# A change to a kernel

A Trainium2 kernel in raw Bass for eight cores. Each change is traced through the code before it is run; then its result is given, and at the end why.

## The inputs

From the reference program:

~~~python
kernel_name = 'mk_sandwich_d1_jaxref_1024_b5df21'
~~~

The reference program's inputs, by name, type and shape, before any split over the cores:

~~~text
L0_attn_x: float32 [4, 4096, 1024]
L0_attn_w_qkv: float32 [3072, 1024]
L0_attn_b_qkv: float32 [3072]
L0_attn_w_out: float32 [1024, 1024]
L0_attn_b_out: float32 [1024]
L0_attn_omega: float32 [2, 16, 64, 32]
L0_attn_quad_nodes: float32 [2]
L0_attn_quad_weights: float32 [2]
L0_ffn_rail_maker: float32 [4, 64, 16, 16]
L0_ffn_rail_up_proj: float32 [4, 64, 64, 16]
L0_ffn_w_cproj: float32 [1024, 16384]
~~~

## The kernel

This version passes the check below. Parts that the changes do not touch are left out, as marked.

~~~python
import numpy as np
from collections import Counter
from contextlib import ExitStack
import concourse.bass as bass
import concourse.mybir as mybir
from concourse.bass_utils import run_bass_kernel_spmd
F32 = mybir.dt.float32
BF16 = mybir.dt.bfloat16
AF = mybir.ActivationFunctionType
ALU = mybir.AluOpType
AP = bass.AP
B, T, DM = 4, 4096, 1024
NOWN = 2048
DB = 8
EPS = 1e-5
E20 = float(np.exp(np.float32(20.0)))
EM20 = float(np.exp(np.float32(-20.0)))
INV_SQRT32 = float(np.float32(1.0) / np.float32(np.sqrt(np.float32(32.0))))
NSCALE = float(2.0 ** 20)
LN_NS_HALF = float(10.0 * np.log(2.0))
NB, NC = 16, 8
# ... lines 22 to 29 left out
SEMS = (
    "din", "deye", "dcst", "dcs2", "dwk0", "dwk1", "dwv0", "dwv1", "dwq", "dwo", "drt", "dbf", "dlo",
    "dxl0", "dxl1", "dxa0", "dxa1", "dao0", "dao1", "dai0", "dai1", "dxt0", "dxt1", "dx10", "dx11", "dl3",
    "dwc00", "dwc01", "dwc10", "dwc11", "dlt", "dxr0", "dxr1", "dxr2", "dxr3", "dout",
    "v_sv", "a_sv", "v_ini", "a_hi", "v_lo", "v_cst", "v_st1", "a_rs1", "v_lnx", "p_tx", "v_tx", "a_tx",
    "p_k", "a_zk", "a_sqk", "p_nk", "v_nk", "a_rnk", "p_mk", "v_znk", "a_fk", "v_fk",
    "p_tk", "v_tk", "p_q", "a_zq", "a_sqq", "p_nq", "v_nq", "a_rnq", "p_bq", "v_znq", "p_mq",
# ... lines 37 to 43 stand in the diff
    if b < 0:
        return []
# ... lines 46 to 53 left out
    own, inner, z_in = NC <= b < NB, a >= NC, z >= NC
    if b == NB - 1:
# ... lines 56 to 60 left out
    if b == NB:
# ... lines 62 to 101 left out
    if b + 1 < NB:
# ... lines 103 to 107 left out
    if b + 1 < NB:
# ... lines 109 to 114 left out
def f_order(b):
    a = b - 1
# ... lines 117 to 123 stand in the diff
    if b == 1:
        return [("KS", 0, 0)]
    if b == NC:
# ... lines 127 to 133 stand in the diff
        o += [("NK", b, 0), ("MK", b, 0), ("MK", b, 1), ("NK", b, 1)]
    elif own:
        o += [("NK", b, 0), ("MK", b, 0), ("MK", b, 1)]
# ... lines 137 to 148 stand in the diff
P_USE = [u for b in range(-1, NB + 1) for u in p_order(b)]
# ... lines 150 to 155 stand in the diff
    return 4 * b + j + 1
def nk_count(b, h):
# ... lines 158 to 162 left out
def build_nc():
    nc = bass.Bass("TRN2", target_bir_lowering=False)
    def dram_in(name, shape):
        return nc.dram_tensor(name, list(shape), F32, kind="ExternalInput")
    x_own = dram_in("x_own", (NOWN, DM))
    x_carry = dram_in("x_carry", (NOWN, DM))
# ... lines 169 to 175 stand in the diff
    rmt = dram_in("rmt", (16, 4096))
    rut = dram_in("rut", (16, 16384))
    wcT = dram_in("wcT", (16384, DM))
    c_eye = dram_in("c_eye", (128, 128))
    c_sel2 = dram_in("c_sel2", (128, 2))
    c_tri = dram_in("c_tri", (128, 128))
    c_diagmask = dram_in("c_diagmask", (128, 128))
    c_selN = dram_in("c_selN", (128, 256))
    c_selT = dram_in("c_selT", (128, 1024))
    y_out = nc.dram_tensor("y_out", [NOWN, DM], F32, kind="ExternalOutput")
    x1_dr = nc.dram_tensor("x1_dr", [NOWN, DM], F32)
    ao_dr = nc.dram_tensor("ao_dr", [NOWN, DM], F32)
    ln3_dr = nc.dram_tensor("ln3_dr", [4 * 128, DM], BF16)
    es = ExitStack()
    with es:
        def sb(n, shp, dt):
            return es.enter_context(nc.sbuf_tensor(n, list(shp), dt))
# ... lines 193 to 195 left out
        selN_bf = sb("selN_bf", (128, 256), BF16)
        sel2_bf = sb("sel2_bf", (128, 2), BF16)
# ... lines 198 to 205 stand in the diff
        cscale_sb = sb("cscale_sb", (128, 1), F32)
        qnw_sb = sb("qnw_sb", (128, 6), F32)
# ... lines 208 to 224 left out
        dnm = sb("dnm", (128, 12), F32)
        nrmK = sb("nrmK", (128, 32), F32)
        rnK = sb("rnK", (128, 32), F32)
        es_rmt = ExitStack()
# ... lines 229 to 234 stand in the diff
        with nc.psum_tensor("psS", [128, 512], F32) as psS, \
             nc.psum_tensor("psX", [128, 1024], F32) as psX, \
             nc.psum_tensor("psF0", [128, 512], F32) as psF0, \
             nc.psum_tensor("psF1", [128, 512], F32) as psF1, \
             nc.psum_tensor("psP0", [128, 512], F32) as psP0, \
             nc.psum_tensor("psP1", [128, 512], F32) as psP1, \
             nc.psum_tensor("psP2", [128, 512], F32) as psP2:
            psF, psP = [psF0, psF1], [psP0, psP1, psP2]
        with nc.psum_tensor("ps_below", [128, 5 * 512], F32), \
             nc.psum_tensor("psPt0", [128, 1024], BF16) as psPt0, \
# ... lines 245 to 250 stand in the diff
        def sba(n, shp, dt):
            return es_attn.enter_context(nc.sbuf_tensor(n, list(shp), dt))
        wk_bf = sba("wk_bf", (128, DB * 1024), BF16)
        wv_bf = sba("wv_bf", (128, DB * 1024), BF16)
        wq_bf = sba("wq_bf", (128, DB * 1024), BF16)
        wout_bf = sba("wout_bf", (128, DB * 1024), BF16)
        with nc.sbuf_tensor("qf_last", [128, 2048], BF16) as qf_last:
            pass
        xl = [sba("xl0", (128, DM), F32), sba("xl1", (128, DM), F32)]
        lnx = [sba("lnx0", (128, DM), BF16), sba("lnx1", (128, DM), BF16)]
        xT = [sba("xT0", (128, 2048), BF16)]
        with nc.sbuf_tensor("ao2", [128, 512], F32) as ao2, \
             nc.sbuf_tensor("ao3", [128, 512], F32) as ao3:
            pass
        xT += [sba("xT1", (128, 2048), BF16)]
# ... lines 266 to 274 left out
        def sbo(n, shp, dt):
            return es_own.enter_context(nc.sbuf_tensor(n, list(shp), dt))
# ... lines 277 to 284 left out
        ctx = [sbo("ctx0", (128, DM), BF16), sbo("ctx1", (128, DM), BF16)]
        ctxT = [sbo("ctxT0", (128, DM), BF16), sbo("ctxT1", (128, DM), BF16)]
        Am = sbo("Am", (128, 2 * 1024), BF16)
        ao = [sbo("ao0", (128, 512), F32), sbo("ao1", (128, 512), F32), ao2, ao3]
        stg = sbo("stg", (128, DM), BF16)
        def x_buf(b, tt):
            return xt[tt] if b == 1 else xl[tt]
        def q_feat(a):
            return qf if a < NB - 1 else qf_last
        def o_buf(a, j):
            return ao[j] if a == NB - 1 else ao[j % 2]
# ... lines 296 to 304 stand in the diff
        wcb = [wc0, sb("wc1", (128, 8 * 1024), BF16)]
        l3 += [sb("l3_%d" % i, (128, 4 * 1024), BF16) for i in range(2, 4)]
# ... lines 307 to 309 left out
        def tensor_program(t):
# ... lines 311 to 320 left out
            def f_bank(use, freed, count):
                assert F_USE[n["F"]] == use
                n["F"] += 1
                k = F_BANK[use]
                if k in heldF:
                    t.wait_ge(S[heldF[k][0]], heldF[k][1])
                heldF[k] = (freed, count)
                return psF[k]
            def turn(bank, src):
                for db in range(DB):
                    m = t.transpose(psPt[bank][:, db * 128:(db + 1) * 128],
                                    src[:, db * 128:(db + 1) * 128], eye_bf[:, :])
                return m
            def tx(b, tt):
                freed = ("v_tx", 2 * b + tt + 1) if b <= NC + 1 else ("a_tx", 2 * (b - NC - 2) + tt + 1)
                k = p_bank(("TX", b, tt), *freed)
                t.wait_ge(S["v_lnx"], 2 * b + tt + 1)
                turn(k, lnx[tt]).then_inc(S["p_tx"], 1)
            def tk(a, c):
                k = p_bank(("TK", a, c), "v_tk", 2 * (a - NC) + c + 1)
                t.wait_ge(S["v_fk"], fk_count(a, 1))
# ... lines 342 to 348 stand in the diff
                t.wait_ge(S["v_lt"], k + 1)
                turn(bank, lnt[k % 2]).then_inc(S["p_tl"], 1)
            def proj(k, w, b, i, jj):
                for db in range(DB):
                    c = db * 1024 + (2 * i + jj) * 128
                    m = t.matmul(psP[k][:, jj * 256:(jj + 1) * 256], w[:, c:c + 128],
                                 AP(xT[b % 2], db * 128, [[2048, 128], [1024, 2], [1, 128]]),
                                 start=(db == 0), stop=(db == DB - 1))
# ... lines 357 to 380 left out
            def proj_v(b, j, part):
                oh, tt = j // 2, j % 2
                if part == 0:
# ... lines 384 to 400 stand in the diff
                for hf in halves:
                    for tt in range(2):
                        for q in range(4):
                            sc, c = (4 * hf + q) * 256 + tt * 128, 16 * hf + 8 * tt + 2 * q
                            m = t.matmul(ps[:, c:c + 2], sq[:, sc:sc + 128], sel2_bf[:, :],
                                         start=True, stop=True)
                m.then_inc(S["p_nk"], 1)
            def om_k(b, u):
                h, tt = u // 2, u % 2
                ps = f_bank(("MK", b, u), "v_znk", k_count(b, u))
                t.wait_ge(S["a_zk"], k_count(b, 2 * h + 1))
                for q in range(4):
                    jb = 4 * h + q
                    m = t.matmul(ps[:, q * 128:(q + 1) * 128],
# ... lines 415 to 417 left out
            def norm_q(b):
                ps = f_bank(("NQ", b, 0), "v_nq", b - NC + 1)
# ... lines 420 to 432 left out
            def spread_q(a, i):
                ps = f_bank(("BQ", a, i), "v_znq", 4 * (a - NC) + i + 1)
                t.wait_ge(S["a_rnq"], a - NC + 1)
                spread(ps, rnQ, i).then_inc(S["p_bq"], 1)
# ... lines 437 to 443 left out
            def om_q(a, i):
                ps = f_bank(("MQ", a, i), "a_fq", 4 * (a - NC) + i + 1)
                t.wait_ge(S["v_znq"], 4 * (a - NC) + i + 1)
                om(ps, znQ, i).then_inc(S["p_mq"], 1)
# ... lines 448 to 462 left out
            def key_sums(a, c, chunks):
                n["ks"] += 1
                ps = f_bank(("KS", a, c), "v_ks", n["ks"])
                t.wait_ge(S["v_fk"], fk_count(a, 1))
                for p in range(8):
                    for cc in chunks:
                        kc = cc * 1024 + p * 128
                        m = t.matmul(ps[:, p:p + 1], kT[a % 2][:, kc:kc + 128], onec[:, :],
                                     start=(cc == chunks[0]), stop=(cc == chunks[-1]))
                m.then_inc(S["p_ks"], 1)
            def scores(a, c, h):
# ... lines 474 to 479 stand in the diff
                    s0 = (4 * h + pp) * 256 + c * 128
                    k0 = c * 1024 + (4 * h + pp) * 128
                    for hh in range(2):
                        kw = {} if hh == 0 else {"tile_position": (64, 0)}
                        m = t.matmul(psX[:, hh * 512 + pp * 128:hh * 512 + pp * 128 + 128],
# ... lines 485 to 488 left out
            def context(a, c, g):
                u = 6 * (a - NC) + 3 * c + g
                ps = psP[p_bank(("C", a, 3 * c + g), "v_ctx", u + 1)]
# ... lines 492 to 494 left out
                h0, h1 = HEADS[g]
                for p in range(h0 // 2, h1 // 2):
                    o = (2 * p - h0) * 65
                    t.matmul(ps[:, o:o + 130], q_feat(a)[:, p * 256 + c * 128:p * 256 + c * 128 + 128],
                             AP(S_sb, p * 132, [[1056, 128], [66, 2], [1, 65]]), start=True, stop=False)
                    for e in range(2):
                        ca = (p // 4) * 1024 + e * 512 + (p % 4) * 128
                        vc = c * 1056 + (2 * p + e) * 66
                        m = t.matmul(ps[:, o + 65 * e:o + 65 * e + 65], Am[:, ca:ca + 128],
                                     va[a % 2][:, vc:vc + 65], start=False, stop=(e == 1))
                m.then_inc(S["p_c"], 1)
            def outp(a, j, part):
                tt, oh = j // 2, j % 2
                if part == 0:
# ... lines 509 to 522 stand in the diff
                    t.wait_ge(S["v_rb"], r)
                else:
                    t.wait_ge(S["drt"], 32)
                for q in range(8):
                    for rg in range(4):
                        fc = (r * 8 + q) * 4 + rg
                        hr = (fc // 32) * 64 + 2 * (fc % 32)
                        m = t.matmul(psX[rg * 32:(rg + 1) * 32, q * 128:(q + 1) * 128],
                                     rmt_bf[0:16, hr * 16:hr * 16 + 32],
                                     rut_bf[0:16, hr * 64:hr * 64 + 128],
# ... lines 533 to 538 stand in the diff
            for i in range(2):
                proj_k(0, i, 0)
# ... lines 541 to 589 left out
            for b in range(2, NC):
# ... lines 591 to 599 left out
                proj_v(b, 0, 1)
                om_k(b, 1)
# ... lines 602 to 607 stand in the diff
                tx(b + 1, 0)
                proj_v(b, 2, 1)
# ... lines 610 to 831 left out
            def rails_batch(k):
# ... lines 833 to 835 left out
                ps = psZ
                if k == 0:
                    ps = psB
                    t.wait_ge(S["dlt"], 16 * 4)
                    t.wait_ge(S["v_A"], 4 * NC)
# ... lines 841 to 846 stand in the diff
                    t.wait_ge(S["a_o"], 4 * NC)
                else:
                    t.wait_ge(S["a_ge"], k)
                t.wait_ge(S["a_tl"], n["tl"])
                for rg in range(4):
                    m = t.matmul(ps[:, rg * 512:(rg + 1) * 512],
# ... lines 853 to 858 left out
            def late_tl(k):
                t.wait_ge(S["a_ge"], n["ra"])
                t.wait_ge(S["v_lt"], k + 1)
                turn(0, lnt[k % 2]).then_inc(S["p_tl"], 1)
# ... lines 863 to 904 left out
        def vector_program(v):
            def stats(dst, src, slot):
                v.bn_stats(st6[:, 12 * slot:12 * slot + 6], src[:, 0:512])
                v.bn_stats(st6[:, 12 * slot + 6:12 * slot + 12], src[:, 512:1024])
                v.drain()
# ... lines 910 to 916 left out
            def ln1_apply(b, tt):
# ... lines 918 to 920 left out
                v.tensor_scalar(lnx[tt][:, :], x_buf(b, tt)[:, :], mv1[:, 2 * tt:2 * tt + 1],
                                rs1[:, 2 + tt:3 + tt], op0=ALU.subtract,
                                op1=ALU.mult).then_inc(S["v_lnx"], 1)
            def tx(b, tt):
                v.wait_ge(S["p_tx"], 2 * b + tt + 1)
                if b >= 2:
                    v.wait_ge(S["p_v"], v_count(b - 2, 3))
                v.tensor_copy(xT[b % 2][:, tt * 1024:tt * 1024 + 1024],
# ... lines 929 to 935 left out
            def tc(a, c):
# ... lines 937 to 942 stand in the diff
                v.wait_ge(S["p_nk"], nk_count(b, h))
                v.tensor_scalar(nrmK[:, c], psF[F_BANK["NK", b, h]][:, c],
                                1e-24, NSCALE, op0=ALU.max, op1=ALU.mult).then_inc(S["v_nk"], 1)
            def norm_q(b):
                v.wait_ge(S["p_nq"], b - NC + 1)
                v.tensor_scalar(nrmQ[:, :], psF[F_BANK["NQ", b, 0]][:, 0:256], 1e-24, NSCALE,
                                op0=ALU.max, op1=ALU.mult).then_inc(S["v_nq"], 1)
            def zn_k(b, u):
# ... lines 951 to 956 left out
                v.tensor_tensor(AP(pk, tt * 512, [[1024, 128], [64, 8], [1, 64]]),
                                AP(psF[F_BANK["MK", b, u]], 0, [[512, 128], [64, 8], [1, 64]]),
                                AP(rnK, 16 * h + 8 * tt, [[32, 128], [1, 8], [0, 64]]),
                                op=ALU.mult).then_inc(S["v_znk"], 1)
            def zn_q(a, i):
# ... lines 962 to 965 left out
                v.tensor_tensor(znQ[:, (i % 2) * 512:(i % 2) * 512 + 512], zQ[:, i * 512:i * 512 + 512],
                                psF[F_BANK["BQ", a, i]][:, :], op=ALU.mult).then_inc(S["v_znq"], 1)
            def feat_k(b, h):
# ... lines 969 to 973 left out
                v.drain()
                v.tensor_tensor(AP(kT[b % 2], h * 512, [[2048, 128], [1024, 2], [1, 512]]),
                                AP(sK, 0, [[1024, 128], [512, 2], [1, 512]]),
                                AP(eK, 0, [[1024, 128], [512, 2], [1, 512]]),
                                op=ALU.mult).then_inc(S["v_fk"], 1)
            def feat_q(a, i):
# ... lines 980 to 985 left out
                v.drain()
                v.tensor_tensor(q_feat(a)[:, i * 512:i * 512 + 512], s, e,
                                op=ALU.mult).then_inc(S["v_fq"], 1)
            def key_sums(a, c, k):
                v.wait_ge(S["p_ks"], k)
                v.tensor_tensor(kc_run[:, :], kc_run[:, :], psF[F_BANK["KS", a, c]][:, 0:8], op=ALU.add)
                v.drain()
# ... lines 993 to 995 left out
            def mask(a, c, h):
# ... lines 997 to 1000 left out
                v.tensor_tensor(AP(Am, h * 1024, [[2048, 128], [128, 8], [1, 128]]),
                                AP(psX, 0, [[1024, 128], [128, 8], [1, 128]]),
                                AP(tri_bf, 0, [[128, 128], [0, 8], [1, 128]]),
                                op=ALU.mult).then_inc(S["v_A"], 1)
            def context(a, c, g):
                u = 6 * (a - NC) + 3 * c + g
                h0, h1 = HEADS[g]
                nh = h1 - h0
                ps = psP[P_BANK["C", a, 3 * c + g]]
# ... lines 1010 to 1012 left out
                v.tensor_scalar(dnm[:, 0:nh], AP(ps, 64, [[512, 128], [65, nh]]), 1e-6, None, op0=ALU.max)
# ... lines 1014 to 1019 stand in the diff
                                op=ALU.mult).then_inc(S["v_ctx"], 1)
            def o_stats(a, j):
                hh, oh = 4 * (a - NC) + j, j % 2
                k = hh // 2
                v.wait_ge(S["a_o"], hh + 1)
                if oh == 0 and k:
                    v.drain()
                v.bn_stats(st2[:, 6 * oh:6 * oh + 6], o_buf(a, j)[:, :]).then_inc(S["v_sh"], 1)
                if oh:
                    v.drain()
                    v.bn_aggr(mv2[:, 2 * k:2 * k + 2], st2[:, 0:12]).then_inc(S["v_s2"], 1)
            def out_resid(k):
# ... lines 1032 to 1035 left out
                v.scalar_tensor_tensor(xt[r][:, :], ai[r][:, :], rs2[:, NT + k:NT + k + 1], xt[r][:, :],
                                       op0=ALU.mult, op1=ALU.add).then_inc(S["v_x1"], 1)
                v.tensor_tensor(cm2[:, k:k + 1], mv2[:, 2 * k:2 * k + 1], rs2[:, NT + k:NT + k + 1],
                                op=ALU.mult)
            def out_stats(k):
                v.drain()
                stats(mv3[:, 2 * (k % 2):2 * (k % 2) + 2], xt[k % 2], k % 2).then_inc(S["v_s3"], 1)
            def out_norm(k):
# ... lines 1044 to 1047 left out
                v.tensor_scalar(lnt[tt][:, :], xt[k % 2][:, :], mv3[:, 2 * tt:2 * tt + 1],
                                rs3[:, 2 + tt:3 + tt], op0=ALU.subtract,
                                op1=ALU.mult).then_inc(S["v_lt"], 1)
            def rails_build(r):
                v.wait_ge(S["p_rb"], r + 1)
                v.tensor_tensor(AP(railsM, r * 1024, [[4096, 128], [128, 8], [1, 128]]),
# ... lines 1054 to 1064 stand in the diff
            ln1_stats(0, 1)
            ln1_apply(0, 0)
# ... lines 1067 to 1075 left out
            v.drain()
            v.tensor_scalar(small_f[:, 3:6], small_f[:, 0:3], 2.0, 1e-18, op0=ALU.mult,
                            op1=ALU.max)
            v.tensor_scalar(svecs[:, 3:6], qnw_sb[:, 0:3], -1.0, None, op0=ALU.mult)
            v.tensor_scalar(small_f[:, 6:9], qnw_sb[:, 3:6], 0.0, 1e-18, op0=ALU.max,
                            op1=ALU.max).then_inc(S["v_sv"], 1)
            tx(1, 0)
# ... lines 1083 to 1089 stand in the diff
            v.drain()
            v.tensor_scalar(svecs[:, 9:12], svecs[:, 6:9], cscale_sb[:, 0:1], None,
                            op0=ALU.mult).then_inc(S["v_cst"], 1)
# ... lines 1093 to 1115 left out
            tx(2, 1)
            feat_k(1, 1)
# ... lines 1118 to 1123 stand in the diff
                zn_k(b, 0)
                zn_k(b, 1)
                ln1_apply(b + 1, 0)
# ... lines 1127 to 1132 stand in the diff
                zn_k(b, 2)
                zn_k(b, 3)
# ... lines 1135 to 1288 left out
            def add_x1(tile, h0, h1):
                r = tile % 4
                c = tile * 1024
                v.wait_ge(S["a_ap"], tile + 1 if tile < NT - 1 else tile + h0 // 512 + 1)
                v.wait_ge(S["dxr%d" % r], 16 * (tile // 4 + 1))
                v.tensor_tensor(oacc[:, c + h0:c + h1], oacc[:, c + h0:c + h1], x1t[r][:, h0:h1],
                                op=ALU.add).then_inc(S["v_fin"], 1)
            def last_stats(tile):
                r = tile % 4
                v.drain()
                stats(mvf[:, 2 * r:2 * r + 2], oacc[:, tile * 1024:(tile + 1) * 1024],
                      tile % 2).then_inc(S["v_sf"], 1)
            def last_bias4(tb):
                v.wait_ge(S["a_rf"], tb + 1)
                v.tensor_tensor(smf[:, 0:4], AP(mvf, 0, [[8, 128], [2, 4]]), rsf[:, 4:8], op=ALU.mult)
                v.drain()
                v.scalar_tensor_tensor(rsf[:, 8:12], smf[:, 0:4], -1.0, cm2[:, 4 * tb:4 * tb + 4],
                                       op0=ALU.mult, op1=ALU.subtract).then_inc(S["v_nmf"], 4)
            def last_bias(tile):
                r = tile % 4
                v.wait_ge(S["a_rf"], 3 + r + 1)
                v.scalar_tensor_tensor(rsf[:, 8 + r:9 + r], smf[:, 4 + r:5 + r], rsf[:, 4 + r:5 + r],
                                       cm2[:, tile:tile + 1], op0=ALU.mult,
                                       op1=ALU.subtract).then_inc(S["v_nmf"], 1)
            for T in range(NSTR * 4):
# ... lines 1314 to 1317 left out
                if T // 4 == LAST:
# ... lines 1319 to 1324 left out
                    v.drain()
                    v.tensor_scalar(smf[:, 4 + r:5 + r], smf[:, r:r + 1], -1.0 / DM, None,
                                    op0=ALU.mult).then_inc(S["v_sm"], 1)
# ... lines 1328 to 1361 left out
        def scalar_program(a_):
            a = a_
            def rstd(ready, count, var, tmp, out, done, eps=EPS):
                a.wait_ge(S[ready], count)
                a.activation(tmp, var, AF.Ln, bias=EPS)
                a.drain()
# ... lines 1368 to 1376 left out
            def tx(b, tt):
                a.wait_ge(S["p_tx"], 2 * b + tt + 1)
                if b - 2 == NC:
                    a.wait_ge(S["p_v"], 4 * (b - 2) + 4)
# ... lines 1381 to 1394 left out
            def square_k(b, j):
                a.drain()
# ... lines 1397 to 1402 left out
            def square_q(b, j):
                a.drain()
# ... lines 1405 to 1407 left out
            def inv_k(b, h, halves):
# ... lines 1409 to 1411 left out
                a.drain()
                a.activation(rnK[:, c], nrmK[:, c], AF.Exp, scale=-0.5,
                             bias=cst_b[:, 2:3]).then_inc(S["a_rnk"], 1)
            def inv_q(b):
                a.wait_ge(S["v_nq"], b - NC + 1)
                a.activation(nrmQ[:, :], nrmQ[:, :], AF.Ln)
                a.drain()
# ... lines 1419 to 1430 left out
            def feat_q(q, i):
# ... lines 1432 to 1436 left out
                ps = psF[F_BANK["MQ", q, i]]
# ... lines 1438 to 1440 left out
            def evict_v(b, j):
                oh, tt = j // 2, j % 2
                a.wait_ge(S["p_v"], v_count(b, j))
# ... lines 1444 to 1454 left out
            def evict_o(q, j):
                hh, oh = 4 * (q - NC) + j, j % 2
                a.wait_ge(S["p_o"], hh + 1)
                if hh >= 2 and hh < 4 * NC - 2:
                    a.wait_ge(S["v_sh"], hh - 1)
                    a.wait_ge(S["dao%d" % oh], 16 * (hh // 2))
                a.copy(o_buf(q, j)[:, :], psP[P_BANK["O", q, j]][:, :]).then_inc(S["a_o"], 1)
# ... lines 1462 to 1468 left out
            def rstd3_two(k):
                a.wait_ge(S["v_s3"], k + 2)
                a.activation(rs3[:, 0:2], AP(mv3, 1, [[4, 128], [2, 2]]), AF.Ln, bias=EPS)
                a.drain()
                a.activation(rs3[:, 2:4], rs3[:, 0:2], AF.Exp, scale=-0.5).then_inc(S["a_r3"], 2)
            def tl(k):
                a.wait_ge(S["p_tl"], k + 1)
                if k < 4:
                    if k:
                        a.wait_ge(S["dl3"], 16 * k)
                    a.copy(stg[:, :], psPt[P_BANK["TL", 0, k]][:, :]).then_inc(S["a_tl"], 1)
                else:
                    bank = P_BANK["TL", 0, k] if k < NA else 0
                    if k == 4:
                        a.wait_ge(S["p_v"], 4 * NB)
                    a.copy(l3[k // 4][:, (k % 4) * 1024:(k % 4) * 1024 + 1024],
                           psPt[bank][:, :]).then_inc(S["a_tl"], 1)
            def gelu(k):
# ... lines 1487 to 1493 left out
                ps = psZ if k else psB
                a.activation(hb[st % 3][:, b * 2048:b * 2048 + 1024], ps[:, 0:1024],
                             AF.Gelu)
                a.activation(hb[st % 3][:, b * 2048 + 1024:(b + 1) * 2048], ps[:, 1024:2048],
                             AF.Gelu).then_inc(S["a_ge"], 1)
            a.wait_ge(S["v_ini"], 1)
# ... lines 1500 to 1506 stand in the diff
            square_k(0, 0)
            a.wait_ge(S["v_sv"], 1)
            a.activation(small_f[:, 9:12], small_f[:, 3:6], AF.Ln)
            a.drain()
            a.activation(svecs[:, 0:3], small_f[:, 9:12], AF.Exp, scale=0.5)
            a.activation(small_f[:, 3:6], small_f[:, 6:9], AF.Ln)
            a.drain()
# ... lines 1514 to 1685 left out
            def last_rstd4(tb):
                a.wait_ge(S["v_sf"], 4 * tb + 4)
                a.activation(rsf[:, 0:4], AP(mvf, 1, [[8, 128], [2, 4]]), AF.Ln, bias=EPS)
                a.drain()
                a.activation(rsf[:, 4:8], rsf[:, 0:4], AF.Exp, scale=-0.5).then_inc(S["a_rf"], 1)
            def last_rstd(tile):
# ... lines 1692 to 1695 left out
                a.drain()
                a.activation(rsf[:, r:r + 1], smf[:, 8 + r:9 + r], AF.Ln, bias=EPS, scale=1.0 / DM)
                a.drain()
                a.activation(rsf[:, 4 + r:5 + r], rsf[:, r:r + 1], AF.Exp,
                             scale=-0.5).then_inc(S["a_rf"], 1)
            def last_apply(tile, h0, h1):
# ... lines 1702 to 1704 left out
                a.activation(acc, acc, AF.Identity, bias=rsf[:, 8 + r:9 + r],
                             scale=rsf[:, 4 + r:5 + r]).then_inc(S["a_ap"], 1)
# ... lines 1707 to 1727 left out
        def tok(dr, k):
            return AP(dr, k * 128 * DM, [[DM, 128], [1, DM]])
        def sync_program(s):
            for tt in range(2):
                s.dma_start(xl[tt][:, :], tok(x_carry, tt)).then_inc(S["dxl%d" % tt], 16)
            for sbuf, dr in ((qnw_sb, qnw_col), (bqkv_sb, bqkv_c), (cscale_sb, cscale)):
                s.dma_start(sbuf[:, :], dr[:, :]).then_inc(S["din"], 16)
            def x_load(b, tt):
                s.wait_ge(S["v_lnx"], 2 * ((b - 1) if b > 2 else 0) + tt + 1)
                src = tok(x_carry, 2 * b + tt) if b < NC else tok(x_own, 2 * (b - NC) + tt)
                s.dma_start(xl[tt][:, :], src).then_inc(S["dxl%d" % tt], 16)
            def spill(a, j):
                hh, oh = 4 * (a - NC) + j, j % 2
# ... lines 1741 to 1753 stand in the diff
                    spill(b - 2, 3)
# ... lines 1755 to 1760 stand in the diff
            s.wait_ge(S["dl3"], 16 * 4)
            s.wait_ge(S["p_v"], 4 * NB)
            for k in range(4):
                s.dma_start(l3[0][:, k * 1024:k * 1024 + 1024], tok(ln3_dr, k)).then_inc(S["dlt"], 16)
            spill(NB - 2, 2)
            spill(NB - 2, 3)
            for j in range(4):
                spill(NB - 1, j)
# ... lines 1769 to 1773 left out
            for k in range(NT):
                s.wait_ge(S["v_fin"], k + 1)
                if k == NT - 1:
                    s.dma_start(AP(y_out, k * 128 * DM, [[DM, 128], [1, 512]]),
                                oacc[:, k * 1024:k * 1024 + 512]).then_inc(S["dout"], 16)
                    s.wait_ge(S["v_fin"], k + 2)
                    s.dma_start(AP(y_out, k * 128 * DM + 512, [[DM, 128], [1, 512]]),
# ... lines 1781 to 1786 left out
        def gpsimd_program(g):
            def wpart(w, col, db0, ndb):
                return (AP(w, db0 * 1024, [[DB * 1024, 128], [1024, ndb], [1, 1024]]),
                        AP(wqkvT, db0 * 128 * 3072 + col, [[3072, 128], [128 * 3072, ndb], [1, 1024]]))
            g.dma_start(eye_bf[:, :], c_eye[:, :]).then_inc(S["deye"], 16)
            for j in range(2):
                g.dma_start(AP(wk_bf, j * 512, [[DB * 1024, 128], [1024, 8], [1, 512]]),
                            AP(wqkvT, 1024 + j * 512, [[3072, 128], [128 * 3072, 8], [1, 512]])
# ... lines 1795 to 1798 left out
            for j in range(2):
                g.dma_start(AP(wv_bf, j * 512, [[DB * 1024, 128], [1024, 8], [1, 512]]),
                            AP(wqkvT, 2048 + j * 512, [[3072, 128], [128 * 3072, 8], [1, 512]])
                            ).then_inc(S["dwv%d" % j], 16)
# ... lines 1803 to 1809 stand in the diff
            g.dma_start(dst, src).then_inc(S["dwq"], 16)
            g.dma_start(AP(wout_bf, 0, [[DB * 1024, 128], [1024, 8], [1, 1024]]),
                        AP(woutT, 0, [[1024, 128], [128 * 1024, 8], [1, 1024]])
                        ).then_inc(S["dwo"], 16)
# ... lines 1814 to 1836 left out
            g.wait_ge(S["v_rb"], 4)
            tile_in(0)
            tile_in(1)
            for k in range(NA):
# ... lines 1841 to 1847 left out
                if k == 4:
                    g.wait_ge(S["p_k"], 4 * NB)
# ... lines 1850 to 1871 left out
def stage_inputs(L0_attn_x, L0_attn_w_qkv, L0_attn_b_qkv, L0_attn_w_out,
                 L0_attn_b_out, L0_attn_omega, L0_attn_quad_nodes,
                 L0_attn_quad_weights, L0_ffn_rail_maker, L0_ffn_rail_up_proj,
                 L0_ffn_w_cproj):
    x = np.ascontiguousarray(np.asarray(L0_attn_x, dtype=np.float32))
# ... lines 1877 to 1884 stand in the diff
    for p in range(8):
        omega_bd[0:64, p, 0:64] = om[2 * p]
        omega_bd[64:128, p, 64:128] = om[2 * p + 1]
    omega_bd = omega_bd.reshape(128, 1024)
    qn = np.asarray(L0_attn_quad_nodes, np.float32)
    qw = np.asarray(L0_attn_quad_weights, np.float32)
    ridx = (np.arange(128) // 32) % 2
    qnw_col = np.ascontiguousarray(np.stack(
        [v for w in (qn, qw) for v in (w[ridx], np.repeat(w[0], 128), np.repeat(w[1], 128))], axis=1))
    rmt = np.ascontiguousarray(
        np.asarray(L0_ffn_rail_maker, np.float32).transpose(3, 0, 1, 2).reshape(16, 4096))
    rut = np.ascontiguousarray(
        np.asarray(L0_ffn_rail_up_proj, np.float32).transpose(3, 0, 1, 2).reshape(16, 16384))
    wcT = np.ascontiguousarray(np.asarray(L0_ffn_w_cproj, np.float32).T)
    c_tri = np.triu(np.ones((128, 128), np.float32))
    c_eye = np.eye(128, dtype=np.float32)
    sel2 = np.zeros((128, 2), np.float32)
    sel2[:64, 0] = 1.0
    sel2[64:, 1] = 1.0
    dmsk = np.zeros((128, 128), np.float32)
# ... lines 1905 to 1907 left out
    selN = np.zeros((128, 8, 32), np.float32)
    selT = np.zeros((128, 8, 128), np.float32)
    for jb in range(8):
        for e in range(2):
            r = 2 * (jb // 4) + e
            selN[64 * e:64 * e + 64, jb, r] = 1.0
# ... lines 1914 to 1920 stand in the diff
    in_maps = []
    for core in range(8):
        b, half = core // 2, core % 2
        m = dict(shared)
        m["x_own"] = np.ascontiguousarray(x[b, half * NOWN:(half + 1) * NOWN, :])
        if half == 1:
            m["x_carry"] = np.ascontiguousarray(x[b, 0:NOWN, :])
            m["cscale"] = np.ones((128, 1), np.float32)
        else:
            m["x_carry"] = np.zeros((NOWN, DM), np.float32)
            m["cscale"] = np.zeros((128, 1), np.float32)
        in_maps.append(m)
    return in_maps
def kernel(L0_attn_x, L0_attn_w_qkv, L0_attn_b_qkv, L0_attn_w_out, L0_attn_b_out,
           L0_attn_omega, L0_attn_quad_nodes, L0_attn_quad_weights,
           L0_ffn_rail_maker, L0_ffn_rail_up_proj, L0_ffn_w_cproj):
    in_maps = stage_inputs(L0_attn_x, L0_attn_w_qkv, L0_attn_b_qkv, L0_attn_w_out,
                           L0_attn_b_out, L0_attn_omega, L0_attn_quad_nodes,
# ... lines 1939 to 1947 left out
~~~

## The check

Each version is built for the chip and then run in the instruction-level simulator with its race detector on. The run must end, and the outputs must be finite and agree with the reference within bounds. A version can fail by a data race, a semaphore race, a deadlock, NaN or inf, wrong values, a read of memory that it has not written, or a refusal by the build. The simulator fills memory that was never written with NaN and refuses most reads of bytes that still belong to an earlier tile.

## Change 1, to the kernel above

~~~diff
--- before.py
+++ after.py
@@ -37,7 +37,7 @@
     "a_fq", "v_fq", "p_v", "a_v", "p_S", "a_S", "p_ks", "v_ks", "p_x", "v_A", "p_c", "v_ctx",
     "p_tc", "v_tc", "p_o", "a_o", "v_sh", "v_s2", "a_r2", "v_x1", "v_s3", "a_r3", "v_lt",
     "p_tl", "a_tl", "p_rb", "v_rb", "p_ra", "a_ge", "p_cp", "v_oa", "v_sf", "v_sm", "a_rf", "v_nmf",
-    "a_ap", "v_fin",
+    "a_ap", "v_fin", "dbv", "v_bs", "p_bw", "v_bw", "v_tr",
 )
 HEADS = ((0, 6), (6, 12), (12, 16))
 def p_order(b):
@@ -117,7 +117,7 @@
     own, inner = NC <= b < NB, a >= NC
     o = []
     if b == NB:
-        return [("KS", a, 0)]
+        return [("KS", a, 0), ("TR", a, 0), ("TR", a, 1)]
     if b == 0:
         return [u for h in range(2) for k in range(2)
                 for u in (("NK", k, h), ("MK", k, 2 * h), ("MK", k, 2 * h + 1))]
@@ -127,7 +127,7 @@
         return ([("NK", b, 0)] + [("MK", b, u) for u in range(4)] + [("KS", a, 0), ("NQ", b, 0),
                 ("BQ", b, 0), ("BQ", b, 1), ("MQ", b, 0), ("MQ", b, 1)])
     if a > NC:
-        o += [("BQ", a, 0), ("BQ", a, 1), ("MQ", a, 0), ("MQ", a, 1)]
+        o += [("BQ", a, 0), ("BQ", a, 1), ("TR", a - 1, 1), ("MQ", a, 0), ("MQ", a, 1)]
     if inner:
         o += [("BQ", a, 2), ("BQ", a, 3), ("MQ", a, 2), ("MQ", a, 3)]
     if b < NC:
@@ -137,12 +137,13 @@
     if b < NB:
         o += [("MK", b, 2), ("MK", b, 3)]
     if b == NB - 1:
-        return o + [("NQ", b, 0), ("KS", a, 0), ("BQ", b, 0), ("BQ", b, 1), ("MQ", b, 0), ("MQ", b, 1),
-                    ("BQ", b, 2), ("BQ", b, 3), ("MQ", b, 2), ("KS", a, 1), ("MQ", b, 3)]
+        return o + [("NQ", b, 0), ("KS", a, 0), ("BQ", b, 0), ("TR", a, 0), ("BQ", b, 1), ("MQ", b, 0),
+                    ("MQ", b, 1), ("BQ", b, 2), ("BQ", b, 3), ("MQ", b, 2), ("KS", a, 1), ("MQ", b, 3),
+                    ("TR", a, 1)]
     if own or a >= 0 and b < NC or inner:
         o += [("KS", a, 0)]
     if inner and own:
-        o += [("KS", a, 1)]
+        o += [("TR", a, 0), ("KS", a, 1)]
     if own:
         o += [("NQ", b, 0)]
     return o
@@ -150,6 +151,7 @@
 F_USE = [u for b in range(NB + 1) for u in f_order(b)]
 P_BANK = {u: i % 3 for i, u in enumerate(P_USE)}
 F_BANK = {u: i % 2 for i, u in enumerate(F_USE)}
+F_BANK["TR", NB - 1, 1] = 1
 def v_count(b, j):
     if b < 2:
         return 4 * (j // 2) + 2 * b + j % 2 + 1
@@ -169,7 +171,8 @@
     cscale = dram_in("cscale", (128, 1))
     wqkvT = dram_in("wqkvT", (DM, 3 * DM))
     bqkv_c = dram_in("bqkv_c", (128, 16))
-    bvo_row = dram_in("bvo_row", (1, 2 * DM))
+    bo_row = dram_in("bo_row", (1, DM))
+    bv_c = dram_in("bv_c", (128, 8))
     woutT = dram_in("woutT", (DM, DM))
     omega_bd = dram_in("omega_bd", (128, 1024))
     qnw_col = dram_in("qnw_col", (128, 6))
@@ -198,8 +201,10 @@
         eye_bf = sb("eye_bf", (128, 128), BF16)
         tri_bf = sb("tri_bf", (128, 128), BF16)
         diagmask_bf = sb("diagmask_bf", (128, 128), BF16)
-        biasrows = sb("biasrows", (128, 2 * DM), BF16)
-        ones = sb("ones", (128, 128), BF16)
+        biasrows = sb("biasrows", (128, DM), BF16)
+        rho = [sb("rho0", (128, 128), BF16), sb("rho1", (128, 128), BF16)]
+        rhoT = [sb("rhoT0", (128, 128), BF16), sb("rhoT1", (128, 128), BF16)]
+        bvc = sb("bvc", (128, 8), F32)
         onec = sb("onec", (128, 1), BF16)
         bqkv_sb = sb("bqkv_sb", (128, 16), F32)
         svecs = sb("svecs", (128, 12), F32)
@@ -229,6 +234,10 @@
         rmt_bf = es_rmt.enter_context(nc.sbuf_tensor("rmt_bf", [16, 4096], BF16))
         es_rmt.close()
         xt = [sb("xt0", (128, DM), F32), sb("xt1", (128, DM), F32)]
+        with nc.sbuf_tensor("bo_f", [1, DM], F32) as bo_f, \
+             nc.sbuf_tensor("bo_hi", [1, DM], BF16) as bo_hi, \
+             nc.sbuf_tensor("bo_lo", [1, DM], BF16) as bo_lo:
+            pass
         ai = [sb("ai0", (128, DM), F32), sb("ai1", (128, DM), F32)]
         lnt = [sb("lnt0", (128, DM), BF16), sb("lnt1", (128, DM), BF16)]
         S = {s: es.enter_context(nc.semaphore("sem_" + s)) for s in SEMS}
@@ -245,6 +254,10 @@
              nc.psum_tensor("psPt1", [128, 1024], BF16) as psPt1, \
              nc.psum_tensor("psPt2", [128, 1024], BF16) as psPt2:
             psPt = [psPt0, psPt1, psPt2]
+        with nc.psum_tensor("ps_below3", [128, 3 * 512], F32), \
+             nc.psum_tensor("psFt0", [128, 1024], BF16) as psFt0, \
+             nc.psum_tensor("psFt1", [128, 1024], BF16) as psFt1:
+            psFt = [psFt0, psFt1]
         psB = es.enter_context(nc.psum_tensor("psB", [128, 2048], F32))
         psZ = es.enter_context(nc.psum_tensor("psZ", [128, 2048], F32))
         es_attn = ExitStack()
@@ -296,9 +309,6 @@
         es_own.close()
         with nc.sbuf_tensor("rut_bf", [16, 16384], BF16) as rut_bf:
             pass
-        with nc.sbuf_tensor("bvo_f", [1, 2 * DM], F32) as bvo_f, \
-             nc.sbuf_tensor("bvo_lo", [1, 2 * DM], BF16) as bvo_lo:
-            pass
         es_attn.close()
         wc0 = sb("wc0", (128, 8 * 1024), BF16)
         l3 = [sb("l3_%d" % i, (128, 4 * 1024), BF16) for i in range(2)]
@@ -342,7 +352,9 @@
                 turn(k, kT[a % 2][:, c * 1024:c * 1024 + 1024]).then_inc(S["p_tk"], 1)
             def tc(a, c):
                 k = p_bank(("TC", a, c), "v_tc", 2 * (a - NC) + c + 1)
+                f_bank(("TR", a, c), "v_tr", 2 * (a - NC) + c + 1)
                 t.wait_ge(S["v_ctx"], 6 * (a - NC) + 3 * c + 3)
+                t.transpose(psFt[F_BANK["TR", a, c]][:, 0:128], rho[c][:, :], eye_bf[:, :])
                 turn(k, ctx[c]).then_inc(S["p_tc"], 1)
             def tl(k):
                 bank = p_bank(("TL", 0, k), "a_tl", k + 1)
@@ -384,17 +396,13 @@
                     p_bank(("V", b, j), "a_v", v_count(b, j))
                     if b == 0 and tt == 0:
                         t.wait_ge(S["dwv%d" % oh], 16)
-                    if b == 0 and j == 0:
-                        t.wait_ge(S["a_hi"], 1)
-                        t.wait_ge(S["dlo"], 16)
                 ps = psP[P_BANK["V", b, j]]
                 for db in range(4 * part, 4 * part + 4):
-                    t.matmul(ps[:, :], xT[b % 2][:, tt * 1024 + db * 128:tt * 1024 + db * 128 + 128],
-                             wv_bf[:, db * 1024 + oh * 512:db * 1024 + oh * 512 + 512],
-                             start=(db == 0), stop=False)
+                    m = t.matmul(ps[:, :], xT[b % 2][:, tt * 1024 + db * 128:tt * 1024 + db * 128 + 128],
+                                 wv_bf[:, db * 1024 + oh * 512:db * 1024 + oh * 512 + 512],
+                                 start=(db == 0), stop=(db == DB - 1))
                 if part:
-                    t.matmul(ps[:, :], ones[:, :], biasrows[:, oh * 512:oh * 512 + 512],
-                             start=False, stop=True).then_inc(S["p_v"], 1)
+                    m.then_inc(S["p_v"], 1)
             def norm_k(b, h, halves):
                 ps = f_bank(("NK", b, h), "v_nk", nk_count(b, h))
                 t.wait_ge(S["a_sqk"], fk_count(b, halves[-1]))
@@ -474,6 +482,8 @@
                 k = 4 * (a - NC) + 2 * c + h
                 if k:
                     t.wait_ge(S["v_A"], k)
+                else:
+                    t.wait_ge(S["v_bw"], 1)
                 t.wait_ge(S["v_fq"], 4 * (a - NC) + 2 * h + 2)
                 t.wait_ge(S["v_tk"], 2 * (a - NC) + c + 1)
                 for pp in range(4):
@@ -509,14 +519,14 @@
                     p_bank(("O", a, j), "a_o", 4 * (a - NC) + j + 1)
                     t.wait_ge(S["v_tc"], 2 * (a - NC) + tt + 1)
                     if a == NC and j == 0:
-                        t.wait_ge(S["dwo"], 16)
+                        t.wait_ge(S["dlo"], 32)
                 ps = psP[P_BANK["O", a, j]]
                 for db in range(4 * part, 4 * part + 4):
                     t.matmul(ps[:, :], ctxT[tt][:, db * 128:db * 128 + 128],
                              wout_bf[:, db * 1024 + oh * 512:db * 1024 + oh * 512 + 512],
                              start=(db == 0), stop=False)
                 if part:
-                    t.matmul(ps[:, :], ones[:, :], biasrows[:, 1024 + oh * 512:1536 + oh * 512],
+                    t.matmul(ps[:, :], rhoT[tt][:, :], biasrows[:, oh * 512:oh * 512 + 512],
                              start=False, stop=True).then_inc(S["p_o"], 1)
             def rails_build(r):
                 if r:
@@ -533,6 +543,16 @@
                                      start=True, stop=True, tile_position=(0, rg * 32),
                                      skip_group_check=True)
                 m.then_inc(S["p_rb"], 1)
+            def bias_build():
+                t.wait_ge(S["dwo"], 16)
+                t.wait_ge(S["v_bs"], 1)
+                t.wait_ge(S["v_rb"], 4)
+                for oh in range(2):
+                    for db in range(DB):
+                        m = t.matmul(psX[:, oh * 512:oh * 512 + 512], lnt[0][:, db * 128:db * 128 + 128],
+                                     wout_bf[:, db * 1024 + oh * 512:db * 1024 + oh * 512 + 512],
+                                     start=(db == 0), stop=(db == DB - 1))
+                m.then_inc(S["p_bw"], 1)
             t.wait_ge(S["deye"], 16)
             tx(0, 0)
             tx(0, 1)
@@ -602,6 +622,8 @@
                 proj_v(b, 1, 0)
                 if 2 <= b < 6:
                     rails_build(b - 2)
+                elif b == 6:
+                    bias_build()
                 proj_v(b, 1, 1)
                 norm_k(b, 1, (1,))
                 proj_v(b, 2, 0)
@@ -841,6 +863,7 @@
                     t.wait_ge(S["a_S"], 1 + 2 * NC - 1)
                     t.wait_ge(S["v_ks"], NC + 2 * NC - 1)
                     t.wait_ge(S["a_fq"], 4 * NC)
+                    t.wait_ge(S["v_tr"], 2 * NC - 1)
                 elif k == 1:
                     t.wait_ge(S["v_ctx"], 6 * NC)
                     t.wait_ge(S["v_tc"], 2 * NC)
@@ -937,6 +960,7 @@
                 v.wait_ge(S["p_tc"], 2 * (a - NC) + c + 1)
                 if a > NC:
                     v.wait_ge(S["p_o"], 4 * (a - 1 - NC) + 2 * c + 2)
+                v.tensor_copy(rhoT[c][:, :], psFt[F_BANK["TR", a, c]][:, 0:128]).then_inc(S["v_tr"], 1)
                 v.tensor_copy(ctxT[c][:, :], psPt[P_BANK["TC", a, c]][:, :]).then_inc(S["v_tc"], 1)
             def norm_k(b, h, halves):
                 c = slice(16 * halves[0], 16 * halves[-1] + 16)
@@ -1014,6 +1038,9 @@
                 v.drain()
                 v.reciprocal(dnm[:, 6:6 + nh], dnm[:, 0:nh])
                 v.drain()
+                v.tensor_tensor(AP(rho[c], h0, [[128, 128], [32, 3], [1, nh]]),
+                                AP(ps, 64, [[512, 128], [0, 3], [65, nh]]),
+                                AP(dnm, 6, [[12, 128], [0, 3], [1, nh]]), op=ALU.mult)
                 v.tensor_tensor(AP(ctx[c], h0 * 64, [[DM, 128], [64, nh], [1, 64]]),
                                 AP(ps, 0, [[512, 128], [65, nh], [1, 64]]),
                                 AP(dnm, 6, [[12, 128], [1, nh], [0, 64]]),
@@ -1054,11 +1081,31 @@
                                 AP(psX, 0, [[1024, 128], [128, 8], [1, 128]]),
                                 AP(diagmask_bf, 0, [[128, 128], [0, 8], [1, 128]]),
                                 op=ALU.mult).then_inc(S["v_rb"], 1)
+            def bias_cols():
+                v.memset(lnt[0][:, :], 0.0)
+                v.wait_ge(S["dbv"], 16)
+                v.drain()
+                for e in range(2):
+                    v.tensor_copy(AP(lnt[0], e * (64 * DM + 1), [[DM, 64], [32, 2], [130, 8]]),
+                                  AP(bvc, e * 64 * 8, [[8, 64], [0, 2], [1, 8]]))
+                v.drain()
+                for e in range(2):
+                    m = v.tensor_tensor(AP(lnt[0], e * (64 * DM + 1) + 64, [[DM, 64], [130, 8]]),
+                                        AP(bvc, e * 64 * 8, [[8, 64], [1, 8]]),
+                                        AP(lnt[0], e * (64 * DM + 1), [[DM, 64], [130, 8]]),
+                                        op=ALU.subtract)
+                m.then_inc(S["v_bs"], 1)
+            def bias_build():
+                v.wait_ge(S["p_bw"], 1)
+                v.tensor_copy(biasrows[:, :], psX[:, :])
+                v.drain()
+                v.tensor_tensor(biasrows[32:48, :], psX[32:48, :], biasrows[32:48, :],
+                                op=ALU.subtract).then_inc(S["v_bw"], 1)
             v.memset(small_f[:, 0:12], 1.0)
             v.memset(cst_b[:, 0:1], EPS)
             v.memset(cst_b[:, 2:3], LN_NS_HALF)
-            v.memset(ones[:, :], 1.0)
-            v.memset(biasrows[:, :], 0.0)
+            for rr in rho:
+                v.memset(rr[:, :], 1.0)
             v.memset(onec[:, :], 1.0)
             v.memset(kc_run[:, :], 0.0).then_inc(S["v_ini"], 1)
             ln1_stats(0, 0)
@@ -1083,7 +1130,7 @@
             tx(1, 1)
             v.wait_ge(S["dbf"], 16)
             v.wait_ge(S["a_hi"], 1)
-            v.tensor_tensor(bvo_lo[:, :], bvo_f[:, :], biasrows[0:1, :],
+            v.tensor_tensor(bo_lo[:, :], bo_f[:, :], bo_hi[:, :],
                             op=ALU.subtract).then_inc(S["v_lo"], 1)
             v.wait_ge(S["a_sv"], 1)
             v.tensor_scalar(svecs[:, 6:9], small_f[:, 0:3], INV_SQRT32, None, op0=ALU.mult)
@@ -1118,6 +1165,8 @@
             key_sums(0, 0, 1)
             for b in range(2, NC):
                 a = b - 1
+                if b == 2:
+                    bias_cols()
                 ln1_stats(b + 1, 0)
                 ln1_stats(b + 1, 1)
                 norm_k(b, 0, (0,))
@@ -1127,6 +1176,8 @@
                 ln1_apply(b + 1, 1)
                 if 2 <= b < 6:
                     rails_build(b - 2)
+                elif b == 6:
+                    bias_build()
                 norm_k(b, 1, (1,))
                 tx(b + 1, 0)
                 feat_k(b, 0)
@@ -1500,7 +1551,7 @@
             a.activation(small_f[:, 9:12], small_f[:, 0:3], AF.Ln)
             ln1_rstd(0)
             a.wait_ge(S["dbf"], 16)
-            a.copy(biasrows[0:1, :], bvo_f[:, :]).then_inc(S["a_hi"], 1)
+            a.copy(bo_hi[:, :], bo_f[:, :]).then_inc(S["a_hi"], 1)
             ln1_rstd(1)
             evict_k(0, 0)
             evict_k(0, 1)
@@ -1741,13 +1792,12 @@
                 s.wait_ge(S["a_o"], hh + 1)
                 s.dma_start(AP(ao_dr, (hh // 2) * 128 * DM + oh * 512, [[DM, 128], [1, 512]]),
                             o_buf(a, j)[:, :]).then_inc(S["dao%d" % oh], 16)
-            s.dma_start(bvo_f[:, :], bvo_row[:, :]).then_inc(S["dbf"], 16)
+            s.dma_start(bo_f[:, :], bo_row[:, :]).then_inc(S["dbf"], 16)
+            s.dma_start(bvc[:, :], bv_c[:, :]).then_inc(S["dbv"], 16)
             for tt in range(2):
                 s.wait_ge(S["dxl%d" % tt], 16)
             for tt in range(2):
                 s.dma_start(xt[tt][:, :], tok(x_carry, 2 + tt)).then_inc(S["dxa%d" % tt], 16)
-            s.wait_ge(S["v_lo"], 1)
-            s.dma_start(biasrows[1:2, :], bvo_lo[:, :]).then_inc(S["dlo"], 16)
             for b in range(NB):
                 if b - 2 >= NC:
                     spill(b - 2, 2)
@@ -1755,6 +1805,11 @@
                 if b + 2 < NB:
                     x_load(b + 2, 0)
                     x_load(b + 2, 1)
+                if b == 6:
+                    s.wait_ge(S["v_bw"], 1)
+                    s.wait_ge(S["v_lo"], 1)
+                    s.dma_start(biasrows[96:97, :], bo_hi[:, :]).then_inc(S["dlo"], 16)
+                    s.dma_start(biasrows[97:98, :], bo_lo[:, :]).then_inc(S["dlo"], 16)
                 if b - 1 >= NC:
                     spill(b - 1, 0)
                     spill(b - 1, 1)
@@ -1803,7 +1858,7 @@
             for sbuf, dr in ((tri_bf, c_tri), (diagmask_bf, c_diagmask), (selN_bf, c_selN),
                              (selT_bf, c_selT)):
                 g.dma_start(sbuf[:, :], dr[:, :]).then_inc(S["dcs2"], 16)
-            g.wait_ge(S["dlo"], 16)
+            g.wait_ge(S["v_lnx"], 4)
             g.dma_start(rmt_bf[:, :], rmt[:, :]).then_inc(S["drt"], 16)
             g.dma_start(rut_bf[:, :], rut[:, :]).then_inc(S["drt"], 16)
             dst, src = wpart(wq_bf, 0, 0, 8)
@@ -1877,8 +1932,8 @@
     wqkvT = np.ascontiguousarray(np.asarray(L0_attn_w_qkv, np.float32).T)
     bqkv = np.asarray(L0_attn_b_qkv, np.float32)
     bqkv_c = np.ascontiguousarray(bqkv[:2048].reshape(16, 128).T)
-    bvo_row = np.ascontiguousarray(np.concatenate(
-        [bqkv[2048:], np.asarray(L0_attn_b_out, np.float32)]).reshape(1, 2 * DM))
+    bv_c = np.ascontiguousarray(bqkv[2048:].reshape(8, 128).T)
+    bo_row = np.ascontiguousarray(np.asarray(L0_attn_b_out, np.float32).reshape(1, DM))
     woutT = np.ascontiguousarray(np.asarray(L0_attn_w_out, np.float32).T)
     om = np.asarray(L0_attn_omega, np.float32).transpose(1, 2, 0, 3).reshape(16, 64, 64)
     omega_bd = np.zeros((128, 8, 128), np.float32)
@@ -1914,7 +1969,7 @@
             selT[32 * (jb % 4) + r, jb, 64 * e:64 * e + 64] = 1.0
     selN = selN.reshape(128, 256)
     selT = selT.reshape(128, 1024)
-    shared = dict(wqkvT=wqkvT, bqkv_c=bqkv_c, bvo_row=bvo_row, woutT=woutT,
+    shared = dict(wqkvT=wqkvT, bqkv_c=bqkv_c, bo_row=bo_row, bv_c=bv_c, woutT=woutT,
                   omega_bd=omega_bd, qnw_col=qnw_col, rmt=rmt, rut=rut,
                   wcT=wcT, c_eye=c_eye, c_sel2=sel2, c_tri=c_tri, c_diagmask=dmsk,
                   c_selN=selN, c_selT=selT)
~~~

### Trace

1. Hunks in order.
- Five semaphores are added: `dbv`, `v_bs`, `p_bw`, `v_bw`, `v_tr`.
- `f_order` gains `TR` uses; `F_BANK["TR", 15, 1] = 1`.
- Inputs become `bo_row` and `bv_c`. `biasrows` halves, `ones` goes, and `rho`, `rhoT`, `bvc` come.
- `bo_f`, `bo_hi`, `bo_lo` take space later given to `ai`; `bvo_f` and `bvo_lo` go.
- `psFt` views the two F banks as BF16.
- PE: `tc` transposes `rho`; `proj_v` loses its bias matmul and two waits; `scores` waits `v_bw`; `outp` uses `rhoT` and waits `dlo` 32; `bias_build` is new; `rails_batch(0)` waits `v_tr`.
- DVE: the `rhoT` copy, the `rho` product, `bias_cols`, `bias_build`, new memsets and `bo_lo`.
- ScalarE writes `bo_hi`. Sync moves the bias DMAs to b == 6. GpSimd waits `v_lnx` 4 instead of `dlo`. Host arrays follow.

2. Algebra. Formerly V carried its bias, so a context row gained bv·den/max(den, 1e-6). Now `rho` holds den·(1/max(den, 1e-6)) per head, from `AP(ps, 64, ...)` and `dnm` column 6 on. The state and the causal part both use the same key weights for values and for the denominator column, so the bias factors out, carry scaling included. The result needs rho_h · Σ bv·Wout, plus bo.

3. `bias_cols` by index. `bv_c[k, db]` is bv[db·128+k]. Head 2·db+e sits in partitions 64e..64e+63 of block db. The target column 128·db + 2·db + e = 130·db + e matches `e * (64 * DM + 1)` with step 130, and the step of 32 gives a second copy. At +64 goes bvc minus its BF16 copy. The last column is 64+1+910 = 975, below 1024. Drains stand after the memset and before the subtract. The two SBUF inputs of the subtract both start at partition 0 or both at 64, which avoids the quadrant hazard in the Trainium skill's VectorE page. `v_bs` is on the last subtract; that engine's queue is strict FIFO.

4. `bias_build` values. Row groups 0 and 32 of psX both hold hi(bv)·W and group 64 holds lo(bv)·W. After the copy, rows 32–47 become psX minus BF16(psX). Summing the three groups restores the product. Rows 96 and 97 receive bo_hi and bo_lo. `rho` columns 96 and 97 keep the memset 1.0, because the product writes only h, 32+h and 64+h, up to 79. Other rows of `biasrows` are zero from the zero columns of `lnt[0]`. The in-place subtract has one PSUM input and a drain before it. Values agree.

5. psX ownership. The PE waits `v_rb` 4, so the last rails read is done. Eight matmuls per half write all 128 partitions of each bank, one group per bank, start on db 0. DVE waits `p_bw`; the first `scores` waits `v_bw` 1. Nothing remains unordered there.

6. Does PE `bias_build` hang at b == 6? It waits `dwo` (issued by GpSimd right after wq), `v_bs` (DVE, b = 2) and `v_rb` 4 (DVE, b = 5). DVE meets its own `bias_build` in the slot where `rails_build` stood, after `ln1_apply(7, 1)`. Sync waits `v_bw` after issuing the loads for block 8; DVE at b = 6 uses block 7, loaded at sync b = 5. No cycle.

7. `lnt[0]` lifetime: written at b = 2, read by PE, next written by `out_norm` in the own phase, after DVE's wait on `p_bw`. It lies after `ai`, so `bo_*` does not touch it: 4 + 2 + 2 KiB on partition 0 equals ai0 plus ai1.

8. `bo_*` against `ai`. `bo_f` is read by ScalarE (`a_hi`) and by DVE (`v_lo`, after waiting `a_hi`). The DMAs out of bo_hi and bo_lo wait `v_lo` and end in `dlo` 32. The first `outp` waits `dlo` 32, and an `ai` load needs attention output, which needs that `outp`. Two DMAs share `dlo`, but the wait asks for their full sum, so the skill's warning about partial counts does not bite. `biasrows[96:98]` is written after `v_bw`, so the DVE write comes first.

9. Removed waits. `proj_v` no longer reads bias rows, so `a_hi` and `dlo` fall with it. GpSimd's `dlo` wait protected `bvo_f` under `rut_bf` (now moved) and xt under `rmt_bf`. rmt_bf is 8 KiB, exactly xt0 and xt1; `v_lnx` 4 is `ln1_apply(1, 1)`, the last read of xt for block 1. Sync's early `v_lo` is gone, yet `x_load(2, tt)` still waits `v_lnx` tt+1. `dwo` is now waited by the PE earlier than `outp`.

10. `tc` and `rho`. PE waits `v_ctx` for group 3, transposes `rho[c]` and then ctx, and increments `p_tc` on the last. DVE waits `p_tc` and, for a > NC, `p_o` 4(a−1−NC)+2c+2, before overwriting `rhoT[c]`. `outp` waits `v_tc`, later on DVE than the `rhoT` copy. Does the next `rho[c]` write wait for the transpose? It has the lifetime of `ctx[c]`, whose wait would be in left-out lines 1010–1012; those lines are unseen. The write itself follows them.

11. F rotation. psFt starts after three banks, so it names psF0 and psF1; 1024 BF16 is 2 KiB. TR coverage: b = 9 gives (8,0); b = 10 gives (8,1) and (9,0); b = 15 gives (13,1), (14,0), (14,1); b = 16 gives (15,0), (15,1). That is 16 uses, each once. `f_bank` frees TR with `v_tr` 2(a−8)+c+1, matching one increment per `tc`. The call positions of `tc` are in left-out lines; an order mismatch would hit the assert in `f_bank`.

12. The override. Counting uses: 12 + 1 + 6·7 = 55, block 8 gives 66, block 9 gives 79, blocks 10–14 give 169, block 15 gives 196. KS(15,0) is index 196, bank 0; TR(15,0) is 197, bank 1; TR(15,1) is 198, naturally bank 0, forced to 1. `heldF` then makes it wait `v_tr` 15. psB covers psS, psX and psF0, so with the override `rails_batch(0)` need not wait for the sixteenth TR; it waits 15. psZ covers psF1, and `rails_batch(1)` waits `v_tc` 16, which follows `v_tr` 16 on DVE. The bank numbers and counts fit each other; whether `tc(15, 0)` precedes `rails_batch(0)` is unseen.

13. Legality. The transposes keep BF16 in and out, 128 contiguous elements, as the PSUM page requires for right placement. DVE takes at most one PSUM input in each two-input operation. SBUF shrinks: 4352 bytes go, about 3104 come. `bvc` is written by its DMA before the `dbv` wait ends.

14. Weighing. No printed line shows a fault. The riskiest access is the forced bank of TR(15,1) beside rails batch 0, closed by `F_BANK["TR", NB - 1, 1] = 1` with `v_tr` 15. What remains is the unseen placement of `tc`, which could give an assert or a hang. The forecast is a pass.

Verdict before the run: it passes the check (chance of passing: 86 in 100).

### Result

The version passed the check. It also gave the right result on a Trainium2 chip.

## Why change 1 passed

A near version read memory that it had not written, or went out of bounds:

~~~text
RuntimeError: Attempt to read data for psum tensor psB (id: 15) accessed memory that's potentially conflicting with
  - psFt0 (line 257, 
~~~

From that version to this one:

~~~diff
--- before.py
+++ after.py
@@ -152,4 +152,5 @@
 P_BANK = {u: i % 3 for i, u in enumerate(P_USE)}
 F_BANK = {u: i % 2 for i, u in enumerate(F_USE)}
+F_BANK["TR", NB - 1, 1] = 1
 def v_count(b, j):
     if b < 2:
~~~

The weakest place is the end of the F rotation. Counting `f_order` up to block 15 gives 12 + 1 + 42 + 11 + 13 + 90 + 27 = 196 uses, so KS(15,0) takes bank 0, TR(15,0) bank 1, and TR(15,1), index 198, would take bank 0. Bank 0 is `psF0`, seen as `psFt0`, and it is the fourth bank of `psB`, which `rails_batch(0)` fills. That batch waits only `t.wait_ge(S["v_tr"], 2 * NC - 1)`, 15 of 16 releases, so it does not wait for TR(15,1).

`F_BANK["TR", NB - 1, 1] = 1` sends that transpose to `psFt1`. There `f_bank` makes it wait for `v_tr` 15, the release of TR(15,0). `psFt1` lies under `psZ`, whose first batch waits `v_tc` 16, and DVE increments `v_tc` after the `rhoT` copy.

The near version differs by that one line. Its message names a read of `psB` conflicting with `psFt0`. The line that differs moves only TR(15,1), so that transpose is the conflicting use of `psFt0`. The read is likely `gelu(0)`, the printed reader of `psB`; the message does not name the instruction. The rule comes from the code (bank index and wait count) and from the message (a tile's bytes must not be taken over before they are read). The near version on a chip was not run.

The trace in hindsight. The forecast was right. Step 12 decided it: index 198, "naturally bank 0, forced to 1", `v_tr` 15, and `psZ` covered by `v_tc` 16 all recount. Steps 10, 11 and 12 leaned on left-out lines: the `ctx[c]` wait and the places where `tc` is called. The pass settles that `f_bank` meets its uses in `F_USE` order and that the kernel ends without a hang. It also settles the order that step 12 left open: rails batch 0 waits `v_tr` 15, the release of TR(15,0), so `tc(15, 0)` must come before it on the PE or the kernel would hang. The near run makes it likely that TR(15,1) is issued after rails batch 0, since a batch issued later would have rewritten the whole bank before `psB` was read."}

To carry over. When a use is added to a modulo bank rotation whose banks are later covered by a wider PSUM tensor, recount the last uses and compare each one's bank with the release count that the wider tensor's first write waits for.
